# Decoder block: masked cross-attention, self-attention and a gated channel-mix feed-forward

A Trainium2 kernel in raw Bass, and a series of changes to it. Each change is traced through the code, then its result is given.

The kernel runs eight batches of cross-attention, the first seven in a hardware loop and the last in a body that also starts the tail of the block. The tensor engine fills three PSUM banks in the order of `WORK` or `WORK_LAST`, and the scalar and vector engines evacuate them; the `Ring` class turns each item's position into a bank and into counts on `filled` and `freed`. Keys, queries and context are split into hi and lo parts, keys and queries are restacked by DMAs from the sync queue, and several small buffers share the bytes of larger ones. After the batches, the tensor, scalar and vector engines walk `TAIL`, a list of (stage, tile) entries sorted by stage number plus `SKEW`, which carries four token tiles through self-attention and the feed-forward. Semaphores alone order the engines and the DMAs.

## The inputs

The reference program's inputs, by name, type and shape:

~~~text
x: float32 [8, 64, 256]
ctx_1024: float32 [8, 1601, 256]
mask_BxSxS2_bf0: bool [8, 64, 1601]
L0_xattn_Wq: float32 [256, 256]
L0_xattn_bq: float32 [256]
L0_xattn_Wk: float32 [256, 256]
L0_xattn_bk: float32 [256]
L0_xattn_Wv: float32 [256, 256]
L0_xattn_bv: float32 [256]
L0_xattn_Wo: float32 [256, 256]
L0_xattn_bo: float32 [256]
L0_attn_Wq: float32 [16, 16, 256]
L0_attn_bq: float32 [16, 16]
L0_attn_Wk: float32 [16, 16, 256]
L0_attn_bk: float32 [16, 16]
L0_attn_Wv: float32 [16, 16, 256]
L0_attn_bv: float32 [16, 16]
L0_attn_Wo: float32 [256, 256]
L0_attn_bo: float32 [256]
L0_ffn_W_r: float32 [256, 256]
L0_ffn_W_k: float32 [256, 256]
L0_ffn_W_v: float32 [256, 256]
L0_ffn_mu_r: float32 [256]
L0_ffn_mu_k: float32 [256]
~~~

## The kernel

This version passes the check below. Parts that the changes do not touch are left out, as marked.

~~~python
import concourse.bass as bass
from concourse import mybir
from contextlib import ExitStack
F32 = mybir.dt.float32
F32R = mybir.dt.float32r
BF16 = mybir.dt.bfloat16
I32 = mybir.dt.int32
U8 = mybir.dt.uint8
ALU = mybir.AluOpType
ACT = mybir.ActivationFunctionType
AX = mybir.AxisListType
P = 128
C_ID, C_PAIR, C_HEAD, C_SIDE = 0, 128, 160, 168
CONSTS = 176
class Ring:
    def __init__(self, banks, filled, freed, per_batch=0):
        self.banks, self.filled, self.freed = banks, filled, freed
        self.n, self.turns = len(banks), per_batch // len(banks)
    def bank(self, u):
        return self.banks[u % self.n]
    def count(self, u, batch):
        return batch * self.turns + u // self.n if self.turns else u // self.n
    def wait_free(self, eng, u, batch=0):
        if u >= self.n:
            eng.wait_ge(self.freed[u % self.n], self.count(u, batch))
    def wait_filled(self, eng, u, batch=0):
        eng.wait_ge(self.filled[u % self.n], self.count(u, batch) + 1)
    def last_fills(self, us):
        last = {}
        for u in us:
            last[u % self.n] = u
        return [(n, u // self.n + 1) for n, u in last.items()]
    def wait_taken(self, eng, us, batch=0):
        for n, count in self.last_fills(us):
            eng.wait_ge(self.freed[n], batch * self.turns + count if self.turns else count)
# ... lines 36 to 38 left out
):
    B, LQ, D = x.shape
    LK = ctx.shape[1]
    H = 16
    DK = D // H
    DH = D // P
    G = H // 2
    PAIR = 2 * DK
    KT = -(-LK // P)
    KTAIL = LK - (KT - 1) * P
    KPAD = KT * P
    CH = 402
    NCH = 4
    KS = NCH * CH
    T = B * LQ
    TJ = T // P
    LAST = B - 1
    QSCALE = -1.0 / DK ** 0.5
    MASKED = 2.0 ** 60
    PADDED = 2.0 ** 100
    EPS = 1e-5
    RSQRT_SEED = 0x5F3759DF
    assert T % P == 0 and KS >= LK and CH % 2 == 0 and 2 * LQ == P
    PT_TILES = [range(0, 2), range(2, 6), range(6, 10), range(10, 13)]
    LAST_PT = len(PT_TILES) - 1
    NV = NC = (KT + 1) // 2
    NK = DH * NCH
    NW = 7
    def turns_of(*turns):
        return [[(item.rstrip("0123456789"), int(item.lstrip("PVCKWYXQ"))) for item in turn.split()] for turn in turns]
    WORK = turns_of(
        "P0 P1 P2 P3 V0 V1 V2",
        "P0 P1 P2 P3 V3 V4 C0 C1",
        "P0 P1 P2 P3 V5 C2 V6 C3",
        "P0 P1 P2 P3 C4 C5 C6",
        "P0 P1 P2 P3 K0 K1 K2",
        "P0 P1 P2 P3 K3 K4 K5",
        "P0 P1 P2 P3 K6",
        "P0 P1 P2 P3 K7",
    )
    WORK_LAST = turns_of(
        "P0 P1 P2 P3 V0 V1 V2",
        "P0 P1 P2 P3 V3 V4 V5",
        "P0 P1 P2 P3 V6 W0 W1",
        "P0 P1 P2 P3 Y0 Y1 Y2 W2",
        "P0 P1 P2 P3 W3 W4 W5",
        "P0 P1 P2 P3 W6 X0 X1",
        "P0 P1 P2 P3 X2 QK0",
        "P0 P1 P2 P3 QK1 QK2",
    )
    EARLY = TJ - 1
    def uses(work):
        order = [("P", g, n) if kind == "P" else (kind, n) for g in range(G) for kind, n in work[g]]
        return {item: n for n, item in enumerate(order)}
    USE, USE_LAST = uses(WORK), uses(WORK_LAST)
    PER = len(USE)
    PIECES = [range(0, 4), range(4, 8), range(8, 12), range(12, KT)]
    XQ = {item: n for n, item in enumerate([("X", 0), ("X", 1), ("Q", 0), ("Q", 1)])}
    FIRST = [("C", n) for n in range(NC)] + [("K", n) for n in range(NK)]
    FUSE = {item: n for n, item in enumerate(FIRST)}
    BASE = len(FIRST)
    STAGES = ["Y", "X", "QK", "V", "S0", "S1", "T0", "T1", "O", "OT", "Y2", "X3", "F", "FV"]
    SKEW = [0, 1, 2, 3]
    TAIL = sorted(((n, j) for n in range(len(STAGES)) for j in range(TJ) if j >= EARLY or n >= 3),
                  key=lambda nj: (nj[0] + SKEW[nj[1]], nj[1]))
    TAIL = [(STAGES[n], j) for n, j in TAIL]
    TUSE = {item: n for n, item in enumerate(TAIL)}
    with ExitStack() as stack:
        def sb(name, shape, dt):
            return stack.enter_context(nc.sbuf_tensor(name, shape, dt))
        def sem(name):
            return stack.enter_context(nc.semaphore(name))
        context = sb("context", [P, KT, D], F32)
        ctxT_hi = sb("ctxT_hi", [P, DH, KPAD], F32R)
        ctxT_lo = sb("ctxT_lo", [P, DH, KPAD], F32R)
        keysT = sb("keysT", [P, 2, DH, KS], F32)
        k_stack = sb("k_stack", [3 * PAIR, G, KS], F32R)
# ... lines 116 to 156 left out
        flat_k = keysT[:, :, :, :].rearrange("p a b c -> p (a b c)")
        def part(flat, at, *shape):
            size = 1
            for s in shape:
# ... lines 161 to 173 left out
        Q_LO_TILE = 4608 // (KT * P)
        score_banks = stack.enter_context(nc.psum_tensor("score_banks", [P, NCH, 512], F32))
        ring_banks = [stack.enter_context(nc.psum_tensor(f"ring{n}", [P, 512], F32)) for n in range(3)]
        pv_bank = stack.enter_context(nc.psum_tensor("pv_bank", [P, 512], F32))
        q_dram = nc.dram_tensor("q_pairs", (2, B, DH, P, P), F32, kind="Internal").ap()
        x_loaded = sem("x_loaded")
        w_loaded = [sem(f"w_loaded{n}") for n in range(3)]
        piece_loaded = [sem(f"piece_loaded{n}") for n in range(len(PIECES))]
        bias_loaded = sem("bias_loaded")
        small_loaded = sem("small_loaded")
        context_loaded = sem("context_loaded")
        mask_loaded = sem("mask_loaded")
        q_hi_stored = sem("q_hi_stored")
        q_lo_stored = sem("q_lo_stored")
        q0_stored = sem("q0_stored")
        q_first_loaded = sem("q_first_loaded")
        q_second_loaded = sem("q_second_loaded")
        stacked = [sem(f"stacked{g}") for g in range(G)]
        tail_w_loaded = sem("tail_w_loaded")
        out_stored = sem("out_stored")
        dve_step = sem("dve_step")
        act_step = sem("act_step")
        pads_ready = sem("pads_ready")
        xn_ready = sem("xn_ready")
        q_scale_ready = sem("q_scale_ready")
        q_pair_ready = sem("q_pair_ready")
# ... lines 200 to 220 left out
        def use(item, last=False):
            return BASE + (USE_LAST if last else USE)[item]
# ... lines 223 to 225 left out
        def wT(n):
            return wT6[:, n] if n < 6 else wT1
        W_Q, W_K, W_V, W_O, W_FR, W_FK, W_FV = range(NW)
        HH = H // DH
        VW = DK + 1
# ... lines 231 to 260 left out
        def load_context(eng, b):
            src = ctx[b] if type(b) is int else \
                ctx.rearrange("b s d -> (b s d)")[bass.ds(b, LK * D)].rearrange("(s d) -> s d", d=D)
            eng.dma_start(context[:, 0:KT - 1, :],
                          src[0:(KT - 1) * P, :].rearrange("(t p) d -> p t d", p=P)).then_inc(context_loaded, 16)
            eng.dma_start(context[0:KTAIL, KT - 1, :], src[(KT - 1) * P:LK, :]).then_inc(context_loaded, 16)
        def stackings(g, b):
            return (b + 1) * 48 + (48 if g == 1 else 0)
        SMALL = 16 * 10
        PADS = 3
        block = stack.enter_context(nc.Block())
        @block.sync
        def _(sp):
            sp.dma_start(xres[:, :, :], x.rearrange("(j b) q d -> (b q) j d", b=2)).then_inc(x_loaded, 16)
            sp.dma_start(cst[:, :], consts).then_inc(x_loaded, 16)
            def load_mask(b):
                for h2 in range(2):
                    src = mask[b] if type(b) is int else \
                        mask.rearrange("b q s -> (b q s)")[bass.ds(b, LQ * LK)].rearrange("(q s) -> q s", s=LK)
                    sp.dma_start(mask_b[h2 * LQ:(h2 + 1) * LQ, :], src).then_inc(mask_loaded, 16)
            def load_q(b, second, pairs=range(4), loaded=None):
                for n, which in enumerate((0, 1, 0)):
                    src = q_dram[which, b, second] if type(b) is int else \
                        q_dram.rearrange("w b h r c -> (w b h r c)")[bass.ds(b + (which * B * DH + second) * P * P, P * P)]\
                        .rearrange("(r c) -> r c", c=P)
                    g = second * 4 + pairs[0]
                    sp.dma_start(q_stack[n * PAIR:(n + 1) * PAIR, g:g + len(pairs), :].bitcast(F32),
                                 src.rearrange("(p r) c -> r p c", p=4)[:, pairs[0]:pairs[-1] + 1])\
                      .then_inc(loaded or (q_second_loaded if second else q_first_loaded), 16)
            def stack_keys(half, pairs=range(4)):
                for p in pairs:
                    g = 4 * half + p
                    for n, which in enumerate((0, 0, 1)):
                        sp.dma_start(k_stack[n * PAIR:(n + 1) * PAIR, g, :].bitcast(F32),
                                     keysT[p * PAIR:(p + 1) * PAIR, which, half, :])\
                          .then_inc(stacked[g], 16)
            def load_piece(n):
                tiles = PIECES[n]
                full = min(tiles[-1] + 1, KT - 1)
                if full > tiles[0]:
                    sp.dma_start(context[:, tiles[0]:full, :],
                                 ctx[0, tiles[0] * P:full * P, :].rearrange("(t p) d -> p t d", p=P)).then_inc(piece_loaded[n], 16)
                if full <= tiles[-1]:
                    sp.dma_start(context[0:KTAIL, KT - 1, :], ctx[0, (KT - 1) * P:LK, :]).then_inc(piece_loaded[n], 16)
            def load_w(n, w):
                sp.dma_start(w_raw[:, n], w.rearrange("(t p) n -> p t n", p=P)).then_inc(w_loaded[n], 16)
# ... lines 307 to 314 left out
            sp.wait_ge(q_hi_ready, 1)
            sp.wait_ge(q_lo_ready, 1)
            for n, src in enumerate((q_pair_hi, q_pair_lo, q_pair_hi)):
                sp.dma_start(q_stack[n * PAIR:(n + 1) * PAIR, 0, :].bitcast(F32),
                             src[0:PAIR, 0, 0].rearrange("p a q -> p (a q)")).then_inc(q_first_loaded, 16)
            for which, src in enumerate((q_pair_hi, q_pair_lo)):
                sp.dma_start(q_dram[which, 0].rearrange("h r c -> r h c"),
                             src[:, :, 0].rearrange("p h a q -> p h (a q)")).then_inc(q0_stored, 16)
            ring.wait_taken(sp, [FUSE["K", n] for n in range(NCH)])
            stack_keys(0, range(0, 1))
            sp.wait_ge(q0_stored, 32)
            load_q(0, 0, range(1, 4), stacked[1])
            stack_keys(0, range(1, 4))
            sp.wait_ge(q_hi_stored, 32)
            sp.wait_ge(q_lo_ready, 3)
            sp.wait_ge(q_first_loaded, 48)
            load_context(sp, 1)
            ring.wait_taken(sp, [FUSE["K", NCH + n] for n in range(NCH)])
            load_q(0, 1)
            stack_keys(1)
            sp.wait_ge(q_lo_stored, 32)
            def body(b, more):
                def known(v):
                    return v if type(v) is int else sp.snap(v)
                in_loop = type(b) is not int
                mask_at = known((b + 1) * (LQ * LK) if in_loop else b + 1)
                q_at = known((b + 1) * (DH * P * P) if in_loop else b + 1)
                context_at = known((b + 2) * (LK * D) if in_loop else b + 2)
                made = known(b + 1)
                half_scored, scored = known(b * G + G // 2), known(b * G + G)
                turns = known(b * ring.turns)
                transposed = known(turns + (use(("C", NC - 1)) // 3 + 1))
                projected = [[(n, known(turns + c)) for n, c in ring.last_fills([use(("K", half * NCH + n)) for n in range(NCH)])]
                             for half in range(DH)]
                sp.wait_ge(mask_ready, made)
                sp.nop(nofuse=True)
                load_mask(mask_at)
                sp.wait_ge(scores_ready, half_scored)
                sp.nop(nofuse=True)
                load_q(q_at, 0)
                if more:
                    sp.wait_ge(ring.filled[use(("C", NC - 1)) % 3], transposed)
                    sp.nop(nofuse=True)
                    load_context(sp, context_at)
                for n, count in projected[0]:
                    sp.wait_ge(ring.freed[n], count)
                    sp.nop(nofuse=True)
                stack_keys(0)
                sp.wait_ge(scores_ready, scored)
                sp.nop(nofuse=True)
                load_q(q_at, 1)
                for n, count in projected[1]:
                    sp.wait_ge(ring.freed[n], count)
                    sp.nop(nofuse=True)
                stack_keys(1)
# ... lines 370 to 383 left out
        def _(pool):
            for n, v in enumerate((bq, bk)):
                pool.dma_start(cols[:, n, :], v.rearrange("(t p) -> p t", p=P),
                               allow_slow_non_contiguous=True).then_inc(bias_loaded, 16)
            pool.memset(ctxT_hi[:, :, LK:KPAD].bitcast(F32), 0.0).then_inc(pads_ready, 1)
            pool.memset(ctxT_lo[:, :, LK:KPAD].bitcast(F32), 0.0).then_inc(pads_ready, 1)
            pool.memset(mask_add[:, LK:KS], PADDED).then_inc(pads_ready, 1)
            for n in range(2):
                pool.dma_start(bv_row[:, n, :], bv.rearrange("(a n) -> a n", a=1).broadcast_to([P, D]))\
                    .then_inc(small_loaded, 16)
            pool.dma_start(bo_row[:, :], bo.rearrange("(a n) -> a n", a=1).broadcast_to([P, D])).then_inc(small_loaded, 16)
            pool.dma_start(wo[:, :, :], Wo.rearrange("(t p) n -> p t n", p=P)).then_inc(small_loaded, 16)
            for n, v in enumerate((sbq, sbk, sbv)):
                pool.dma_start(sbv_col[:, n, :], v.rearrange("h d -> (h d)").rearrange("(t p) -> p t", p=P),
                               allow_slow_non_contiguous=True)\
                    .then_inc(small_loaded, 16)
            pool.dma_start(sbo_row[:, :], sbo.rearrange("(a n) -> a n", a=1).broadcast_to([P, D]))\
                .then_inc(small_loaded, 16)
            for n, v in enumerate((mu_r, mu_k)):
                pool.dma_start(mus[:, n, 0, :], v.rearrange("(t p) -> p t", p=P),
                               allow_slow_non_contiguous=True).then_inc(small_loaded, 16)
            pool.wait_ge(w_hi_ready, 2)
            nc.gpsimd.tensor_tensor(wv_lo[:, :, :], w_raw[:, 2], wv_hi[:, :, :], ALU.subtract).then_inc(wv_ready, 1)
            for which, (src, ready, count) in enumerate(((q_pair_hi, q_hi_ready, 2), (q_pair_lo, q_lo_ready, 3))):
                pool.wait_ge(ready, count)
                for half in range(DH):
                    pool.dma_start(q_dram[which, 1:B, half].rearrange("b r c -> r b c"),
                                   src[:, half, 1:B].rearrange("p b a q -> p b (a q)")).then_inc((q_hi_stored, q_lo_stored)[which], 16)
            pool.wait_ge(small_loaded, SMALL)
            pool.wait_ge(xn_ready, TJ)
            for j in range(TJ):
                nc.gpsimd.tensor_tensor(xres[:, j, :], xres[:, j, :], bo_row[:, :], ALU.add).then_inc(bo_added, 1)
            def add_bias(j):
                pool.wait_ge(xn2_ready, j + 1)
                nc.gpsimd.tensor_tensor(xres[:, j, :], xres[:, j, :], sbo_row[:, :], ALU.add).then_inc(bias_added, 1)
            for j in range(EARLY):
                add_bias(j)
            pool.wait_ge(pv_free, 2 * B + 1)
            for j in range(TJ):
                wait_qk(pool, j)
                if j >= 2:
                    tring.wait_filled(pool, TUSE["S1", j - 2])
                for b2 in range(2):
                    nc.gpsimd.tensor_tensor(
# ... lines 428 to 433 left out
        def _(act):
            def copy(dst, src):
                return nc.scalar.activation(dst, src, ACT.Copy)
            def context_hi(n, u, b):
                tiles = min(2, KT - 2 * n)
                width = P * tiles if n < NC - 1 else KTAIL
                ring.wait_filled(act, u, b)
                src = ring.bank(u)[:, :].rearrange("p (t k) -> p t k", t=DH)[:, :, 0:width]
                copy(ctxT_hi[:, :, 2 * n * P:2 * n * P + width], src).then_inc(hi_ready, 1)
            def keys_hi(n, u, b, first=False):
                half, c = divmod(n, NCH)
                ring.wait_filled(act, u, b)
                if c == 0 and not first:
                    for g in range(4 * half, 4 * half + 4):
                        act.wait_ge(stacked[g], stackings(g, b))
                nc.scalar.activation(keysT[:, 0, half, c * CH:(c + 1) * CH].bitcast(F32R), ring.bank(u)[:, 0:CH],
                                     ACT.Identity, bias=cols[:, 1, half:half + 1]).then_inc(hi_ready, 1)
            def exps(b, g):
                s = b * G + g
                act.wait_ge(masked_ready, s + 1)
                nc.scalar.activation(probs[:, g % 2, 0:KS], probs[:, g % 2, 0:KS], ACT.Exp,
                                     bias=xmin[:, g % 2:g % 2 + 1], scale=-1.0,
                                     accum_out=psums[:, g:g + 1]).then_inc(probs_ready, 1)
            def take_qk(j, bank, freed):
                for n, dst in enumerate((q2T, k2T)):
                    for half in range(DH):
                        at = (n * DH + half) * P
                        last = nc.scalar.activation(dst[:, j, half], bank[:, at:at + P], ACT.Identity,
                                                    bias=sbv_col[:, n, half:half + 1])
                last.then_inc(freed, 1)
            for n in range(NC):
                context_hi(n, FUSE["C", n], 0)
                if n == 2:
                    for half in range(DH):
                        xq.wait_filled(act, XQ["X", half])
                        copy(xnT[:, half, :], xq.bank(XQ["X", half])).then_inc(xq.freed[XQ["X", half]], 1)
                if n == 3:
                    for i, hi in ((1, wk_hi), (2, wv_hi)):
                        act.wait_ge(w_loaded[i], 16)
                        copy(hi[:, :, :], w_raw[:, i]).then_inc(w_hi_ready, 1)
                if n == NC - 1:
                    act.wait_ge(q_scale_ready, 1)
                    for half in range(DH):
                        xq.wait_filled(act, XQ["Q", half])
                        for h2 in range(2):
                            last = nc.scalar.activation(
                                q_pair[:, half, :, h2, :], xq.bank(XQ["Q", half]).rearrange("p (b q) -> p b q", q=LQ),
                                ACT.Identity, bias=q_bias[:, half, h2:h2 + 1], scale=q_scale[:, h2:h2 + 1])
                        last.then_inc(xq.freed[XQ["Q", half]], 1)
            xq.wait_taken(act, [XQ["Q", half] for half in range(DH)])
            for lo, hi in ((0, 1), (1, B)):
                copy(q_pair_hi[:, :, lo:hi].rearrange("p t b a q -> p t (b a q)").bitcast(F32R),
                     q_pair[:, :, lo:hi].rearrange("p t b a q -> p t (b a q)")).then_inc(q_hi_ready, 1)
                for n in range(NK) if lo == 0 else ():
                    keys_hi(n, FUSE["K", n], 0, first=True)
            exps(0, 0)
            def body(b, last):
                for g in range(G):
                    if g == Q_LO_TILE:
                        act.wait_ge(q_lo_stored, 32)
                    for kind, n in (WORK_LAST if last else WORK)[g]:
                        u = use(("P", g, n) if kind == "P" else (kind, n), last)
                        if kind == "P":
                            ring.wait_filled(act, u, b)
                            bank, tiles = ring.bank(u), PT_TILES[n]
                            done = copy(probsT[:, g % 4, tiles[0]:tiles[-1] + 1, :],
                                        bank[:, 0:len(tiles) * P].rearrange("p (t c) -> p t c", c=P))
                            if g % 4 == 3 and n == LAST_PT:
                                done = copy(recipT[:, :], bank[:, 3 * P:4 * P])
                            done.then_inc(ring.freed[u % 3], 1)
                        if kind == "P" and n == LAST_PT and g < G - 1:
                            exps(b, g + 1)
                        elif kind == "P" and n == LAST_PT and not last:
                            exps(b + 1, 0)
                        if kind == "C":
                            context_hi(n, u, b)
                        if kind == "W":
                            ring.wait_filled(act, u, b)
                            copy(wT(n)[:, :, :], ring.bank(u)[:, :].rearrange("p (t d) -> p t d", t=DH))\
                                .then_inc(ring.freed[u % 3], 1)
                        if kind == "K":
                            keys_hi(n, u, b)
                        if kind == "X":
                            ring.wait_filled(act, u, b)
                            nc.scalar.activation(xnT2[:, n].rearrange("p t c -> p (t c)"), ring.bank(u)[:, 0:D], ACT.Copy)\
                                .then_inc(ring.freed[u % 3], 1)
                        if kind == "QK":
                            ring.wait_filled(act, u, b)
                            take_qk(n, ring.bank(u), ring.freed[u % 3])
            with act.Fori(0, LAST) as b:
                body(b, False)
            body(LAST, True)
            act.wait_ge(pv_free, 2 * B + 1)
            for stage, j in TAIL:
                u = TUSE[stage, j]
                if stage in ("Y", "O", "Y2", "FV"):
                    continue
                tring.wait_filled(act, u)
                bank, freed = tring.bank(u), tring.freed[u % tring.n]
                if stage == "X":
                    copy(xnT2[:, j].rearrange("p t c -> p (t c)"), bank[:, 0:D]).then_inc(freed, 1)
# ... lines 535 to 543 left out
                elif stage in ("S0", "S1"):
                    half = int(stage[1])
                    tring.wait_taken(act, [u])
                    rows = p2[:, (j % 2) * 2 + half]
                    nc.scalar.activation(rows, rows, ACT.Exp, scale=DK ** -0.5).then_inc(p2_ready[half], 1)
                elif stage in ("T0", "T1"):
                    if j >= 2:
                        tring.wait_filled(act, TUSE["O", j - 2])
                    copy(p2T[:, (j % 2) * 2 + int(stage[1])], bank[:, :].rearrange("p (g c) -> p g c", c=P))                        .then_inc(freed, 1)
                elif stage == "OT":
# ... lines 554 to 563 left out
                elif stage == "F":
                    keys = kaT[:, j].rearrange("p t c -> p (t c)")
                    nc.scalar.activation(keys, bank[:, 0:D], ACT.Relu).then_inc(relu_ready, 1)
                    nc.scalar.activation(gate[:, j], bank[:, D:2 * D], ACT.Tanh, scale=0.5).then_inc(freed, 1)
                    act.wait_ge(relu_ready, j + 1)
                    nc.scalar.activation(keys, keys, ACT.Square).then_inc(ka_ready, 1)
        @block.vector
        def _(dve):
            steps = [0]
            def link(ins):
                steps[0] += 1
                ins.then_inc(dve_step, 1)
                dve.wait_ge(dve_step, steps[0])
# ... lines 577 to 602 left out
            def add_projection(j, bank, freed):
                nc.vector.tensor_tensor(xres[:, j, :], bank[:, 0:D], xres[:, j, :], ALU.add).then_inc(freed, 1)
            dve.wait_ge(x_loaded, 32)
            layernorm(range(TJ), xn, xn_ready)
# ... lines 607 to 612 left out
            def make_mask(b):
                dve.wait_ge(mask_loaded, (b + 1) * 32)
                nc.vector.tensor_scalar(mask_add[:, 0:LK], mask_b[:, :], MASKED, None, ALU.mult).then_inc(mask_ready, 1)
                dve.wait_ge(mask_ready, b + 1)
            def context_lo(n, u, b, at):
                tiles = min(2, KT - 2 * n)
                width = P * tiles if n < NC - 1 else KTAIL
                dve.wait_ge(hi_ready, at)
                src = ring.bank(u)[:, :].rearrange("p (t k) -> p t k", t=DH)[:, :, 0:width]
                nc.vector.tensor_tensor(ctxT_lo[:, :, 2 * n * P:2 * n * P + width], src,
                                        ctxT_hi[:, :, 2 * n * P:2 * n * P + width], ALU.subtract)\
                    .then_inc(ring.freed[u % 3], 1)
            def keys_lo(n, u, b, at):
                half, c = divmod(n, NCH)
                dve.wait_ge(hi_ready, at)
                nc.vector.scalar_tensor_tensor(
                    out=keysT[:, 1, half, c * CH:(c + 1) * CH].bitcast(F32R), in0=ring.bank(u)[:, 0:CH],
                    scalar=cols[:, 1, half:half + 1], in1=keysT[:, 0, half, c * CH:(c + 1) * CH],
                    op0=ALU.add, op1=ALU.subtract).then_inc(ring.freed[u % 3], 1)
            def mask_scores(b, g):
                dve.wait_ge(scores_ready, b * G + g + 1)
                dve.nop(nofuse=True)
                nc.vector.tensor_tensor_reduce(
                    out=probs[:, g % 2, 0:KS].rearrange("p (n c) -> p n c", n=NCH),
                    in0=score_banks[:, :, 0:CH], in1=mask_add[:, :].rearrange("p (n c) -> p n c", n=NCH),
                    scale=1.0, scalar=3.0e38, op0=ALU.add, op1=ALU.min,
                    accum_out=xmin[:, g % 2:g % 2 + 1]).then_inc(masked_ready, 1)
            HI = NC + NK
            def q_lo(step, half, lo, hi):
                dve.wait_ge(q_hi_ready, step)
                flat = [v[:, half, lo:hi].rearrange("p b a q -> p (b a q)") for v in (q_pair, q_pair_hi, q_pair_lo)]
                return nc.vector.tensor_tensor(flat[2].bitcast(F32R), flat[0], flat[1], ALU.subtract)
            for n in range(NC):
                context_lo(n, FUSE["C", n], 0, n + 1)
                if n == 3:
                    dve.wait_ge(w_hi_ready, 1)
                    nc.vector.tensor_tensor(wk_lo[:, :, :], w_raw[:, 1], wk_hi[:, :, :], ALU.subtract).then_inc(wk_ready, 1)
            q_lo(1, 0, 0, 1)
            q_lo(1, 1, 0, 1).then_inc(q_lo_ready, 1)
            nc.vector.memset(probs[:, :, KS:KPAD], 0.0).then_inc(pv_free, 1)
            for n in range(NK):
                keys_lo(n, FUSE["K", n], 0, NC + n + 1)
                if n == 2:
                    dve.wait_ge(pads_ready, PADS)
                    make_mask(0)
            dve.wait_ge(pv_free, 1)
            mask_scores(0, 0)
            for half in range(DH):
                q_lo(2, half, 1, B).then_inc(q_lo_ready, 1)
            dve.wait_ge(small_loaded, SMALL)
            nc.vector.tensor_scalar(mus[:, :, 1, :], mus[:, :, 0, :], -1.0, 1.0, ALU.mult, ALU.add)
            def body(b, last):
                made = 0
                for g in range(G):
                    if g < G - 1:
                        mask_scores(b, g + 1)
                    elif not last:
                        make_mask(b + 1)
                        mask_scores(b + 1, 0)
                    for kind, n in (WORK_LAST if last else WORK)[g]:
                        u = use(("P", g, n) if kind == "P" else (kind, n), last)
                        if kind == "V":
                            ring.wait_filled(dve, u, b)
                            tiles = min(2, KT - 2 * n)
                            nc.vector.tensor_tensor(
                                values[:, 2 * n:2 * n + tiles, :],
                                ring.bank(u)[:, 0:tiles * D].rearrange("p (t d) -> p t d", d=D),
                                bv_row[:, 0:tiles, :], ALU.add).then_inc(ring.freed[u % 3], 1)
                        elif kind in "CK":
                            made += 1
                            (context_lo if kind == "C" else keys_lo)(n, u, b, (b + 1) * HI + made)
                        elif kind == "Y":
                            if n == 0:
                                dve.wait_ge(bo_added, TJ)
                                dve.wait_ge(tail_w_loaded, 16 * NW)
                            ring.wait_filled(dve, u, b)
                            add_projection(n, ring.bank(u), ring.freed[u % 3])
                            if n == EARLY - 1:
                                ring.wait_taken(dve, [use(("Y", j), last) for j in range(EARLY)], b)
                                layernorm(range(EARLY), xn2, xn2_ready)
                    if g % 4 == 2:
                        h = 2 * b + g // 4
                        dve.wait_ge(probs_ready, b * G + g + 2)
                        nc.vector.reciprocal(precip[:, :], psums[:, g - 2:g + 2]).then_inc(recip_step, 1)
                        dve.wait_ge(recip_step, h + 1)
                        nc.vector.tensor_tensor(
                            pair_recip[:, :, :], precip[:, :].unsqueeze(2).broadcast_to([P, 4, PAIR]),
                            pair_mask.unsqueeze(1).broadcast_to([P, 4, PAIR]), ALU.mult).then_inc(pair_recip_ready, 1)
                    if g % 4 == 3:
                        h = 2 * b + g // 4
                        dve.wait_ge(pv_ready, h + 1)
                        nc.vector.tensor_tensor(prod[:, :, :].rearrange("p h q -> p (h q)"), pv_bank[:, 0:P],
                                                recipT[:, :], ALU.mult).then_inc(prod_ready, 1)
                        dve.wait_ge(prod_ready, h + 1)
                        at = b * LQ
                        dst = attnT[:, g // 4, at:at + LQ] if type(b) is int else attnT[:, g // 4, bass.ds(at, LQ)]
                        nc.vector.tensor_tensor(dst, prod[:, 0, :], prod[:, 1, :], ALU.add).then_inc(pv_free, 1)
            with dve.Fori(0, LAST) as b:
                body(b, False)
# ... lines 712 to 715 left out
            for stage, j in TAIL:
# ... lines 717 to 719 left out
                if stage != "V":
                    tring.wait_filled(dve, u)
                bank, freed = tring.bank(u), tring.freed[u % tring.n]
                if stage == "Y":
                    add_projection(j, bank, freed)
                    tring.wait_taken(dve, [u])
                    layernorm([j], xn2, xn2_ready)
                elif stage == "V":
                    wait_qk(dve, j)
                    if j >= 2:
                        tring.wait_filled(dve, TUSE["S0", j - 2])
                    for b2 in range(2):
                        nc.vector.tensor_tensor(
# ... lines 733 to 735 left out
                elif stage in ("S0", "S1"):
# ... lines 737 to 739 left out
                    if j >= 2:
                        tring.wait_filled(dve, TUSE["T0" if half == 0 else "T1", j - 2])
                    nc.vector.tensor_tensor(p2[:, (j % 2) * 2 + half], s,
                                            max2[:, j, half, :].unsqueeze(2).broadcast_to([P, HH, LQ]),
                                            ALU.subtract).then_inc(freed, 1)
                elif stage == "O":
                    o = bank[:, 0:G * 2 * VW].rearrange("p (h d) -> p h d", d=VW)
                    link(nc.vector.reciprocal(recip2[:, j, :], o[:, :, DK]))
                    nc.vector.tensor_tensor(o2[:, j].rearrange("p (h d) -> p h d", d=DK), o[:, :, 0:DK],
                                            recip2[:, j, :].unsqueeze(2).broadcast_to([P, H, DK]), ALU.mult).then_inc(freed, 1)
                elif stage == "Y2":
                    dve.wait_ge(bias_added, j + 1)
                    add_projection(j, bank, freed)
                    tring.wait_taken(dve, [u])
                    layernorm([j], xn2, xn3_ready)
                elif stage == "X3":
                    dve.wait_ge(scaled_ready, j + 1)
                    for n, dst in ((0, xrT), (1, xkT)):
                        for half in range(DH):
                            mixed = dst[:, j, half].rearrange("p (b q) -> p b q", q=LQ)[:, :, 1:LQ]
                            before = bank[:, half * P:(half + 1) * P].rearrange("p (b q) -> p b q", q=LQ)[:, :, 0:LQ - 1]
                            last = nc.vector.scalar_tensor_tensor(
                                out=mixed, in0=before, scalar=mus[:, n, 1, half:half + 1], in1=mixed,
                                op0=ALU.mult, op1=ALU.add)
                    last.then_inc(freed, 1)
                elif stage == "FV":
                    tring.wait_taken(dve, [TUSE["F", j]])
                    nc.vector.scalar_tensor_tensor(out=gate[:, j], in0=gate[:, j], scalar=1.0, in1=bank[:, 0:D],
                                                   op0=ALU.add, op1=ALU.mult).then_inc(freed, 1)
                    tring.wait_taken(dve, [u])
                    nc.vector.scalar_tensor_tensor(out=xres[:, j, :], in0=gate[:, j], scalar=0.5, in1=xres[:, j, :],
                                                   op0=ALU.mult, op1=ALU.add).then_inc(sum_ready, 1)
        @block.tensor
        def _(pe):
            def transposes(dst, srcs):
                for n, src in enumerate(srcs):
                    rows, width = src.shape[0], src.shape[1]
                    last = nc.tensor.transpose(dst[0:width, n * P:n * P + rows], src, ident[0:rows, 0:rows])
                return last
            def accumulate(dst, terms):
                for n, (a, c) in enumerate(terms):
                    last = nc.tensor.matmul(dst, a, c, start=(n == 0), stop=(n == len(terms) - 1))
                return last
            def three_passes(dst, terms):
                terms = [t for ah, al, bh, bl in terms for t in ((ah, bh), (al, bh), (ah, bl))]
                for n, (a, c) in enumerate(terms):
                    last = nc.tensor.matmul(dst, a, c, start=(n == 0), stop=(n == len(terms) - 1))
                return last
            def context_transposes(n, u, b, wait):
                ring.wait_free(pe, u, b)
                if wait is None:
                    for i, tiles in enumerate(PIECES):
                        if 2 * n in tiles or min(2 * n + 1, KT - 1) in tiles:
# ... lines 793 to 819 left out
            def project_output(j, bank, w):
                return accumulate(bank[:, 0:D], [(attnT[:, t, j * P:(j + 1) * P], w[:, t, :]) for t in range(DH)])
            def transpose_tokens(j, bank):
                return transposes(bank, [xn2[:, j, half * P:(half + 1) * P] for half in range(DH)])
# ... lines 824 to 861 left out
            def body(b, last_batch):
                for g in range(G):
                    if g < G - 1:
                        scores(b, g + 1)
                    elif not last_batch:
                        scores(b + 1, 0)
                    for kind, n in (WORK_LAST if last_batch else WORK)[g]:
                        u = use(("P", g, n) if kind == "P" else (kind, n), last_batch)
                        if kind == "P":
                            if n == 0:
                                pe.wait_ge(probs_ready, b * G + g + 1)
                            ring.wait_free(pe, u, b)
                            srcs = [probs[:, g % 2, t * P:(t + 1) * P] for t in PT_TILES[n]]
                            if g % 4 == 3 and n == LAST_PT:
                                pe.wait_ge(pair_recip_ready, 2 * b + g // 4 + 1)
                                srcs.append(pair_recip[:, :, :].rearrange("p a b -> p (a b)"))
                            transposes(ring.bank(u), srcs).then_inc(ring.filled[u % 3], 1)
                            continue
                        if kind == "V":
                            project_values(n, u, b)
                        elif kind == "C":
                            context_transposes(n, u, b, (b + 1) * 32)
                        elif kind == "W":
                            ring.wait_free(pe, u, b)
                            if n == 0:
                                pe.wait_ge(tail_w_loaded, 16 * NW)
                            for half in range(DH):
                                for t in range(DH):
                                    at = half * D + t * P
                                    last = nc.tensor.transpose(ring.bank(u)[:, at:at + P],
                                                               w_nat[:, n, t, half * P:(half + 1) * P], ident)
                            last.then_inc(ring.filled[u % 3], 1)
                        elif kind == "Y":
                            ring.wait_free(pe, u, b)
                            project_output(n, ring.bank(u), wo).then_inc(ring.filled[u % 3], 1)
                        elif kind == "X":
                            ring.wait_free(pe, u, b)
                            pe.wait_ge(xn2_ready, n + 1)
                            transpose_tokens(n, ring.bank(u)).then_inc(ring.filled[u % 3], 1)
                        elif kind == "QK":
                            ring.wait_taken(pe, [use((k, m), True) for k, m in (("X", n), ("W", NW - 1))], b)
                            ring.wait_free(pe, u, b)
                            project_qk(n, ring.bank(u)).then_inc(ring.filled[u % 3], 1)
                        else:
                            if n == 0:
                                ring.wait_taken(pe, [use(("C", m)) for m in range(NC)], b)
                            project_keys(n, u, b, False)
                    if g % 4 == 3:
                        need = [use(("P", i, f), last_batch) for i in range(g - 3, g + 1) for f in range(len(PT_TILES))]
                        if g == 3:
                            need = [use(("V", n), last_batch) for n in range(NV)] + need
                        pe.wait_ge(pv_free, 2 * b + g // 4 + 1)
                        ring.wait_taken(pe, need, b)
                        for t in range(KT):
                            for p in range(4):
                                ch = (g - 3 + p) * PAIR
                                last = nc.tensor.matmul(pv_bank[p * PAIR:(p + 1) * PAIR, 0:P],
                                                        values[:, t, ch:ch + PAIR], probsT[:, p, t, :],
                                                        start=(t == 0), stop=(t == KT - 1))
                        last.then_inc(pv_ready, 1)
# ... lines 922 to 987 left out
_INS = ["x", "ctx_1024", "mask_BxSxS2_bf0",
# ... lines 989 to 1001 left out
def kernel(**inputs):
# ... lines 1003 to 1008 left out
    for name in _INS:
        a = _np.ascontiguousarray(inputs[name])
        arrays[f"in_{name}_dram"] = a
        args.append(nc.dram_tensor(f"in_{name}_dram", a.shape, _mybir.dt.from_np(a.dtype), kind="ExternalInput").ap())
    a = shape_constants(_np)
    arrays["in_consts_dram"] = a
    args.append(nc.dram_tensor("in_consts_dram", a.shape, _mybir.dt.from_np(a.dtype), kind="ExternalInput").ap())
    args.append(nc.dram_tensor("out_0_dram", (8, 64, 256), _mybir.dt.float32, kind="ExternalOutput").ap())
# ... lines 1017 to 1020 left out
~~~

## The check

Each version is built for the chip and then run in the instruction-level simulator with its race detector on. The run must end, and the outputs must be finite and agree with the reference within bounds. A version can fail by a data race (a PSUM bank conflict among them), a semaphore race, a deadlock, NaN or inf, wrong values, a read of memory that it has not written, or a refusal by the build. The simulator fills memory that was never written with NaN and refuses most reads of bytes that still belong to an earlier tile.

## Change 1, to the kernel above

~~~diff
--- before.py
+++ after.py
@@ -98,7 +98,8 @@
     FUSE = {item: n for n, item in enumerate(FIRST)}
     BASE = len(FIRST)
     STAGES = ["Y", "X", "QK", "V", "S0", "S1", "T0", "T1", "O", "OT", "Y2", "X3", "F", "FV"]
-    SKEW = [0, 1, 2, 3]
+    SKEW = [0, 0, 2, 2]
+    NORM_TILES = [range(0, 2), range(2, 3), range(3, 4)]
     TAIL = sorted(((n, j) for n in range(len(STAGES)) for j in range(TJ) if j >= EARLY or n >= 3),
                   key=lambda nj: (nj[0] + SKEW[nj[1]], nj[1]))
     TAIL = [(STAGES[n], j) for n, j in TAIL]
@@ -517,9 +518,6 @@
                             ring.wait_filled(act, u, b)
                             nc.scalar.activation(xnT2[:, n].rearrange("p t c -> p (t c)"), ring.bank(u)[:, 0:D], ACT.Copy)\
                                 .then_inc(ring.freed[u % 3], 1)
-                        if kind == "QK":
-                            ring.wait_filled(act, u, b)
-                            take_qk(n, ring.bank(u), ring.freed[u % 3])
             with act.Fori(0, LAST) as b:
                 body(b, False)
             body(LAST, True)
@@ -681,6 +679,14 @@
                         elif kind in "CK":
                             made += 1
                             (context_lo if kind == "C" else keys_lo)(n, u, b, (b + 1) * HI + made)
+                        elif kind == "QK":
+                            ring.wait_filled(dve, u, b)
+                            for i, dst in enumerate((q2T, k2T)):
+                                for half in range(DH):
+                                    at = (i * DH + half) * P
+                                    done = nc.vector.tensor_scalar(dst[:, n, half], ring.bank(u)[:, at:at + P],
+                                                                   sbv_col[:, i, half:half + 1], None, ALU.add)
+                            done.then_inc(ring.freed[u % 3], 1)
                         elif kind == "Y":
                             if n == 0:
                                 dve.wait_ge(bo_added, TJ)
~~~

The change moves the last batch's QK evacuation from the scalar engine to `nc.vector.tensor_scalar` adds, sets `SKEW` to `[0, 0, 2, 2]` and defines `NORM_TILES`. Two things are to be checked: whether the vector engine's QK branch fills `q2T` and `k2T` and raises `ring.freed` once per bank, and whether every wait between tiles in the reordered `TAIL` names a stage that can finish first.

On the vector engine `elif kind in "CK"` is a substring test, and `"QK"` is not a substring of `"CK"`, so a QK item reaches the new branch. There `ring.wait_filled(dve, u, b)` precedes four `tensor_scalar` adds, two destinations by two halves, each reading 128 columns of the bank. The bias `sbv_col` is covered by `dve.wait_ge(small_loaded, SMALL)` ahead of the body. The scalar branch is gone, and only the fourth add carries `.then_inc(ring.freed[u % 3], 1)`. The vector queue is strict FIFO, so each bank is read in full and counted once. In the printed code the QK fills wait for takes by the scalar engine and, ahead of QK1, for the `pair_recip_ready` that the vector engine raises after QK0, so no cycle forms.

`TAIL` sorts by stage number plus skew, ties by `j`. Tiles 0 and 1 have V, S0, S1, T0, T1 and O at 3 to 8; tiles 2 and 3 have them at 5 to 10. V waits for S0 and S1 of tile `j - 2`: 5 against 4 and 5. S0 and S1 wait for T0 and T1: 6 against 6, 7 against 7. T0 waits for O: 8 against 8. The smaller `j` wins every tie. Tile 3's QK is at 4, its V at 5. Each wait names an earlier entry.

Verdict: it passes the check.

Result: the version passed the check.

## Change 2, to the kernel above

~~~diff
--- before.py
+++ after.py
@@ -183,8 +183,7 @@
         small_loaded = sem("small_loaded")
         context_loaded = sem("context_loaded")
         mask_loaded = sem("mask_loaded")
-        q_hi_stored = sem("q_hi_stored")
-        q_lo_stored = sem("q_lo_stored")
+        q_stored = sem("q_stored")
         q0_stored = sem("q0_stored")
         q_first_loaded = sem("q_first_loaded")
         q_second_loaded = sem("q_second_loaded")
@@ -325,14 +324,14 @@
             sp.wait_ge(q0_stored, 32)
             load_q(0, 0, range(1, 4), stacked[1])
             stack_keys(0, range(1, 4))
-            sp.wait_ge(q_hi_stored, 32)
+            sp.wait_ge(q_stored, 32)
             sp.wait_ge(q_lo_ready, 3)
             sp.wait_ge(q_first_loaded, 48)
             load_context(sp, 1)
             ring.wait_taken(sp, [FUSE["K", NCH + n] for n in range(NCH)])
             load_q(0, 1)
             stack_keys(1)
-            sp.wait_ge(q_lo_stored, 32)
+            sp.wait_ge(q_stored, 64)
             def body(b, more):
                 def known(v):
                     return v if type(v) is int else sp.snap(v)
@@ -408,7 +407,7 @@
                 pool.wait_ge(ready, count)
                 for half in range(DH):
                     pool.dma_start(q_dram[which, 1:B, half].rearrange("b r c -> r b c"),
-                                   src[:, half, 1:B].rearrange("p b a q -> p b (a q)")).then_inc((q_hi_stored, q_lo_stored)[which], 16)
+                                   src[:, half, 1:B].rearrange("p b a q -> p b (a q)")).then_inc(q_stored, 16)
             pool.wait_ge(small_loaded, SMALL)
             pool.wait_ge(xn_ready, TJ)
             for j in range(TJ):
@@ -484,13 +483,13 @@
             for lo, hi in ((0, 1), (1, B)):
                 copy(q_pair_hi[:, :, lo:hi].rearrange("p t b a q -> p t (b a q)").bitcast(F32R),
                      q_pair[:, :, lo:hi].rearrange("p t b a q -> p t (b a q)")).then_inc(q_hi_ready, 1)
-                for n in range(NK) if lo == 0 else ():
+                for n in range(6) if lo == 0 else range(6, NK):
                     keys_hi(n, FUSE["K", n], 0, first=True)
             exps(0, 0)
             def body(b, last):
                 for g in range(G):
                     if g == Q_LO_TILE:
-                        act.wait_ge(q_lo_stored, 32)
+                        act.wait_ge(q_stored, 64)
                     for kind, n in (WORK_LAST if last else WORK)[g]:
                         u = use(("P", g, n) if kind == "P" else (kind, n), last)
                         if kind == "P":
@@ -655,10 +654,10 @@
                 if n == 2:
                     dve.wait_ge(pads_ready, PADS)
                     make_mask(0)
+                if n >= NK - 2:
+                    q_lo(2, n - (NK - 2), 1, B).then_inc(q_lo_ready, 1)
             dve.wait_ge(pv_free, 1)
             mask_scores(0, 0)
-            for half in range(DH):
-                q_lo(2, half, 1, B).then_inc(q_lo_ready, 1)
             dve.wait_ge(small_loaded, SMALL)
             nc.vector.tensor_scalar(mus[:, :, 1, :], mus[:, :, 0, :], -1.0, 1.0, ALU.mult, ALU.add)
             def body(b, last):
~~~

The change merges `q_hi_stored` and `q_lo_stored` into `q_stored`, and moves the second `q_pair_hi` copy and the `q_lo` calls for later batches in among the key evacuations. Two things are to be checked: whether `q_stored` at 32 proves both `q_pair_hi` stores have landed before `load_context(sp, 1)`, and whether `keys_hi`, `keys_lo` and `q_lo` wait on each other without a cycle.

Pool issues four stores on `q_stored`: two of `q_pair_hi`, then, once `q_lo_ready` is 3, two of `q_pair_lo`. Each adds 16, for 64 in all, and SP waits with `sp.wait_ge(q_stored, 32)`. The Trainium skill's page on DMA says that a Pool transfer's 16 arrives as single increments from 16 engines, and that two transfers in flight on one semaphore can fill each other's count. `q_lo_ready` comes from the vector engine's `q_lo`, which waits for no store, so a lo store can start while a hi store is in flight. Sixteen from the first hi store, ten from the second and six from a lo store make 32, with six shares of a hi store outstanding.

The scalar engine raises `q_hi_ready` to 2 between `keys_hi` 5 and 6. `keys_lo` 6 needs `hi_ready` at 7 + 7 = 14, and the `q_lo` after it needs 2, already raised by then. That part has no cycle.

The wait at 32 can be met by hi or lo increments, so `load_context(sp, 1)` stands behind a semaphore race.

Verdict: it fails with a semaphore race.

Result: the version failed with a semaphore race.

~~~text
SemaphoreRace: SP (I-91) waits for semaphore $112 q_stored >= 32, which can be met by Pool (I-320) (incremented it to 16), Pool (I-321) (incremented it to 32) and also by Pool (I-323) (incremented it to 48), Pool (I-324) (incremented it to 64): on hardware the wait may pass after either.
~~~

## Change 3, to the kernel above

~~~diff
--- before.py
+++ after.py
@@ -655,10 +655,10 @@
                 if n == 2:
                     dve.wait_ge(pads_ready, PADS)
                     make_mask(0)
+                if n >= NK - 2:
+                    q_lo(2, n - (NK - 2), 1, B).then_inc(q_lo_ready, 1)
             dve.wait_ge(pv_free, 1)
             mask_scores(0, 0)
-            for half in range(DH):
-                q_lo(2, half, 1, B).then_inc(q_lo_ready, 1)
             dve.wait_ge(small_loaded, SMALL)
             nc.vector.tensor_scalar(mus[:, :, 1, :], mus[:, :, 0, :], -1.0, 1.0, ALU.mult, ALU.add)
             def body(b, last):
~~~

The change moves the two `q_lo` calls for batches 1 onward from after `mask_scores(0, 0)` to after the last two `keys_lo` calls. Two things are to be checked: whether the scalar engine can raise `q_hi_ready` to 2 while `keys_lo` for the last chunk is still to come, and whether the bytes of `q_pair_lo` have no pending reader at the earlier point.

The scalar program runs `keys_hi` for all eight K items before the copy that raises `q_hi_ready` to 2, and the vector program now asks for 2 between `keys_lo` 6 and 7. K7 is use 7 + 7 = 14 on bank 2. Its `wait_free` needs 14 // 3 = 4 takes of that bank, the fourth being use 11, K4. `keys_lo` 4 stands ahead of the new call, and `keys_hi` with `first=True` waits only for the fill. So the scalar engine passes K7 and raises `q_hi_ready` without `keys_lo` 7.

The moved calls write `q_pair_lo[:, half, 1:B]`. SP's early DMAs read batch index 0 of it; Pool's stores of `1:B` wait for `q_lo_ready` at 3, one from batch 0 and one per half. The move skips the wait on `scores_ready` in `mask_scores(0, 0)`, yet `q_hi_ready` at 2 still puts `q_lo` behind `keys_hi` 7 and so behind all eight K fills. The scalar engine holds its `probsT` copies at turn `Q_LO_TILE` = 4608 // 1664 = 2 until the lo stores land. The bytes are free.

Verdict: it passes the check.

Result: the version passed the check.

## Change 4, on top of change 1

~~~diff
--- before.py
+++ after.py
@@ -756,8 +756,10 @@
                 elif stage == "Y2":
                     dve.wait_ge(bias_added, j + 1)
                     add_projection(j, bank, freed)
-                    tring.wait_taken(dve, [u])
-                    layernorm([j], xn2, xn3_ready)
+                    tiles = next(t for t in NORM_TILES if j in t)
+                    if j == tiles[-1]:
+                        tring.wait_taken(dve, [TUSE["Y2", i] for i in tiles])
+                        layernorm(tiles, xn2, xn3_ready)
                 elif stage == "X3":
                     dve.wait_ge(scaled_ready, j + 1)
                     for n, dst in ((0, xrT), (1, xkT)):
~~~

The change makes stage Y2 run `layernorm` once per group of `NORM_TILES`, after the group's last projection, instead of once per tile. Two things are to be checked: whether `TAIL` places every Y2 of a group before any work the vector engine needs from that group's `xn3_ready`, and whether the grouped `tring.wait_taken` covers every `xres` write that `layernorm` reads.

With `SKEW` at `[0, 0, 2, 2]`, Y2 of tiles 0 and 1 both sort at 10 and are adjacent in `TAIL`. X3 of those tiles sorts at 11, after O of tiles 2 and 3. Y2 of tiles 2 and 3 sort at 12, each its own group, with X3 at 13. The vector engine therefore meets `layernorm(range(0, 2), xn2, xn3_ready)` right after tile 1's projection and has no X3 wait on `scaled_ready` ahead of it. A group call counts per tile: `layernorm(range(TJ), xn, xn_ready)` already feeds Pool's wait for `TJ`, and `layernorm(range(EARLY), xn2, xn2_ready)` feeds `add_bias`, which waits for 1, 2 and 3.

`add_projection` writes `xres[:, j, :]` and raises `freed` with that same instruction. The grouped wait lists `TUSE["Y2", i]` for every tile of the group; `last_fills` keeps the newest use per bank and asks for `u // self.n + 1` takes, which includes older uses of that bank. Each tile's Y2 has also passed `dve.wait_ge(bias_added, j + 1)`, so Pool's addition to that `xres` tile has finished. Every row that `layernorm` reads is complete.

Verdict: it passes the check.

Result: the version passed the check.

## Change 5, to the kernel above

~~~diff
--- before.py
+++ after.py
@@ -99,8 +99,10 @@
     BASE = len(FIRST)
     STAGES = ["Y", "X", "QK", "V", "S0", "S1", "T0", "T1", "O", "OT", "Y2", "X3", "F", "FV"]
     SKEW = [0, 1, 2, 3]
+    LATE_SKEW = [2, 2, 2, 3]
+    NORM_TILES = [range(0, 3), range(3, 4)]
     TAIL = sorted(((n, j) for n in range(len(STAGES)) for j in range(TJ) if j >= EARLY or n >= 3),
-                  key=lambda nj: (nj[0] + SKEW[nj[1]], nj[1]))
+                  key=lambda nj: (nj[0] + (SKEW if nj[0] < STAGES.index("X3") else LATE_SKEW)[nj[1]], nj[1]))
     TAIL = [(STAGES[n], j) for n, j in TAIL]
     TUSE = {item: n for n, item in enumerate(TAIL)}
     with ExitStack() as stack:
~~~

The change orders stages X3, F and FV in `TAIL` by a new `LATE_SKEW` of `[2, 2, 2, 3]` and defines `NORM_TILES`, leaving earlier stages on `SKEW`. Two things are to be checked: whether every engine's `tring` fills and frees proceed in the new order without a cycle, and whether `xrT`, `xkT`, `kaT` and `gate` stay intact with three tiles in those stages together.

Stages up to Y2 keep `SKEW`, so Y2 sorts at 10, 11, 12 and 13 for the four tiles. X3 is now at 13, 13, 13 and 14, F at 14, 14, 14 and 15, FV at 15, 15, 15 and 16. Each tile's Y2 precedes its X3, and F precedes the FV whose `tring.wait_taken(dve, [TUSE["F", j]])` names it. Within a stage the tiles still ascend, so the `j + 1` waits on `scaled_ready` and `relu_ready` are reached in counting order. The waits on `j - 2` lie in V to T1, whose keys are untouched. `TUSE` is built from `TAIL`, and `wait_free` for use `u` needs the take of `u - n`, a lower index. All these waits point backwards, so no circle closes.

Three tiles pass X3 before the first F, and three pass F before the first FV. X3 writes `dst[:, j, half]` of `xrT` and `xkT`, F writes `kaT[:, j]` and `gate[:, j]`, and FV updates `gate[:, j]` and `xres[:, j, :]`. The index is the full `j`, while the buffers indexed by `j % 2`, `p2` and `p2T` among them, are used in earlier stages. No tile overwrites another's values.

Verdict: it passes the check.

Result: the version passed the check.

## Change 6, to the kernel above

~~~diff
--- before.py
+++ after.py
@@ -67,9 +67,9 @@
     def turns_of(*turns):
         return [[(item.rstrip("0123456789"), int(item.lstrip("PVCKWYXQ"))) for item in turn.split()] for turn in turns]
     WORK = turns_of(
-        "P0 P1 P2 P3 V0 V1 V2",
+        "P0 P1 P2 V0 P3 V1 V2",
         "P0 P1 P2 P3 V3 V4 C0 C1",
-        "P0 P1 P2 P3 V5 C2 V6 C3",
+        "P0 P1 P2 P3 V5 V6 C2 C3",
         "P0 P1 P2 P3 C4 C5 C6",
         "P0 P1 P2 P3 K0 K1 K2",
         "P0 P1 P2 P3 K3 K4 K5",
~~~

The change reorders `WORK`, putting V0 between P2 and P3 in the first turn and V6 before C2 in the third. Two things are to be checked: whether the ring banks and counts derived from `USE` still match the order in which each engine fills and frees them, and whether every C item overwrites `ctxT_hi` and `ctxT_lo` tiles only after the V items reading them finish.

`uses(WORK)` numbers the items in the printed order, and the tensor, scalar and vector bodies all iterate `WORK[g]` and look up the same `u`. The list still has 54 items, 18 turns of three banks. Turn 0 is now P0 to P2 at 0 to 2, V0 at 3, P3 at 4, V1 at 5, V2 at 6. `wait_free` makes V0 need P0's take, P3 need P1's and V2 need V0's, all earlier on the engine that takes them. C and K items keep their relative order, so `(b + 1) * HI + made` still matches the scalar engine's `hi_ready` increments. C6 stays at item 29, so SP's `transposed` count is unchanged.

C item n rewrites context tiles 2n and 2n + 1, the pair whose values V item n makes. C0 and C1 follow V0 to V4; in turn 2 V5 and V6 sit at 19 and 20, C2 and C3 at 21 and 22. The Trainium skill's page on TensorE says matmuls complete in program order, so a C bank's fill follows the V matmuls. `context_hi` waits for that fill and `context_lo` for `hi_ready`, so neither overwrites a tile still being read.

Verdict: it passes the check.

Result: the version passed the check.
